# A change to a kernel

A Trainium2 kernel in raw Bass. Each change is traced through the code before it is run; then its result is given, and at the end why.

## The inputs

The reference program's inputs, by name, type and shape:

~~~text
x: float32 [100000, 64]
src: int32 [25000]
dst: int32 [25000]
edge_attr_16: float32 [25000, 16]
edge_attr_32: float32 [25000, 32]
edge_attr_4: float32 [25000, 4]
L0_gnn_W1: float32 [64, 80]
L0_gnn_W2: float32 [64, 64]
L0_gnn_attn: float32 [128]
L0_gnn_bias: float32 [64]
L1_gnn_w_l: float32 [3, 64, 64]
L1_gnn_b_l: float32 [3, 64]
L1_gnn_w_r: float32 [3, 64, 64]
L1_gnn_gamma: float32 [3, 64]
L1_gnn_beta: float32 [3, 64]
L1_gnn_w_res: float32 [64, 64]
L1_gnn_b_res: float32 [64]
L1_gnn_w_fc: float32 [64, 64]
L1_gnn_b_fc: float32 [64]
L2_gnn_W_msg: float32 [2, 132, 64]
L2_gnn_b_msg: float32 [2, 64]
L2_gnn_W_ih: float32 [2, 64, 192]
L2_gnn_W_hh: float32 [2, 64, 192]
L2_gnn_b_ih: float32 [2, 192]
L2_gnn_b_hh: float32 [2, 192]
L3_gnn_W1: float32 [160, 128]
L3_gnn_b1: float32 [128]
L3_gnn_W2: float32 [128, 64]
L3_gnn_b2: float32 [64]
L3_gnn_Wn: float32 [64, 64]
L3_gnn_bn: float32 [64]
~~~

## The kernel

This version passes the check below. Parts that the changes do not touch are left out, as marked.

~~~python
from contextlib import ExitStack
import concourse.bass as bass
from concourse import mybir
F32 = mybir.dt.float32
I32 = mybir.dt.int32
ALU = mybir.AluOpType
ACT = mybir.ActivationFunctionType
P = 128
D = 64
H = 2
COLS = 512
TILE = H * COLS
Q = COLS // P
B = 4
# ... lines 15 to 18 left out
def build(nc, a, out):
    N = a["x"].shape[0]
    E = a["src"].shape[0]
    TM = -(-N // TILE)
    TE = -(-E // TILE)
    SLOTS = TE * TILE
    LAST_E = E - (TE - 1) * TILE
    LAST_P = LAST_E // Q
    assert LAST_E % Q == 0 and LAST_E <= COLS and N < OUTSIDE and N % 8 == 0
# ... lines 28 to 36 left out
    PHASES = [
        ("src", TE, chain + saves),
# ... lines 39 to 50 left out
    STEP = {"src": (1, 2), "d0": (1, 2), "d1": (2, 1), "d2": (2, 1), "d3": (2, 1), "d4": (2, 1), "d5": (1, 1),
            "d6": (1, 0)}
    NODES = {ph: f"nodes_{ph}" for ph, (_, batches) in STEP.items() if batches}
    node_batch, n = {}, 0
    for ph, node_ph in NODES.items():
# ... lines 56 to 59 left out
        PHASES.append((node_ph, M * (n - node_batch[node_ph]), chain + norm(6) + save(7)))
# ... lines 61 to 75 left out
    ROUNDS = {"src": 10, "d0": 9, "d1": 3, "d2": 3, "d3": 4, "d4": 4, "d5": 5, "d6": 5, "nodes": 10}
# ... lines 77 to 84 left out
    GATHERS = {"src": 8, "d0": 16, "d1": 8, "d2": 8, "d3": 8, "d4": 8, "d5": 8, "d6": 16}
    STORES = {"src": 6, "d0": 2, "d1": 2, "d2": 2, "d3": 2, "d4": 2, "d5": 2}
# ... lines 87 to 95 left out
    with ExitStack() as ctx:
        def sb(name, shape, dt=F32):
            return ctx.enter_context(nc.sbuf_tensor(name, shape, dt))
        def dram(name, shape, dt=F32):
            return nc.dram_tensor(name, shape, dt, kind="Internal").ap()
        def sem(name):
            return ctx.enter_context(nc.semaphore(name))
        S = {k: sem(k) for k in count}
# ... lines 104 to 109 left out
        weights_in, zeroed, consts, prep_pe, prep_dve = (sem(n) for n in (
            "weights_in", "zeroed", "consts", "prep_pe", "prep_dve"))
        pad_filled, pad_put, ids_in, ids_ready, fills, iota_done, id_steps, ident_zero = (
            sem(n) for n in ("pad_filled", "pad_put", "ids_in", "ids_ready", "fills", "iota_done", "id_steps",
# ... lines 114 to 117 left out
        map_got = [sem(f"map_got{b}") for b in range(B)]
        dst_pad = dram("dst_pad", (P * (TE * 8 + 1),), I32)
        src_pad = dram("src_pad", (SLOTS,), I32)
        node_slot = dram("node_slot", (N, 1), I32)
        table = {l: dram(f"table{l}", (2 * SLOTS, D)) for l in range(1, 7)}
        state = {l: dram(f"state{l}", (TE * P, COLS)) for l in range(1, 7)}
        same_d = dram("same_d", (TE * P, COLS))
        degree_d = dram("degree_d", (TE * P, COLS))
        inv_degree_d = dram("inv_degree_d", (TE * P, COLS))
        def ring(name, edge, node=0, cols=COLS, dt=F32):
            tiles = [sb(f"{name}{b}", [P, cols], dt) for b in range(edge + node)]
            return tiles[:edge] * (B // edge) + tiles[edge:]
        rows, rows_o, X, Y = (ring(n, B, M) for n in ("rows", "rows_o", "X", "Y"))
        Z, R, W = (ring(n, M, M) for n in "ZRW")
        rows2, edges, SAME, DEG, MSG = (ring(n, B) for n in ("rows2", "edges", "SAME", "DEG", "MSG"))
        IDS = ring("IDS", B, 0, COLS + 1, I32)
        XS, EF, AG, DN, DC = (ring(n, 2) for n in ("XS", "EF", "AG", "DN", "DC"))
        MX = ring("MX", 2, 0, COLS + 1)
        carry = sb("carry", [P, 1])
        def banks(name):
            b = [ctx.enter_context(nc.psum_tensor(f"{name}{b}", [P, COLS], F32)) for b in range(4)]
            return b[:2] * 2 + b[2:]
        PA, PB = banks("PA"), banks("PB")
        NT = 10
        names = (["wr0", "wr1", "wr2", "wfc", "wl0", "wl1", "wl2", "wn", "w1x", "w1e", "w2", "wres"]
                 + [f"{n}{t}" for t in range(2) for n in ("msg_s", "msg_d", "msg_e", "ih_r", "ih_z", "ih_n",
                                                          "hh_r", "hh_z", "hh_n")])
        wraw = sb("wraw", [P, len(names), P])
        wat = {n: wraw[:, i, :] for i, n in enumerate(names)}
        wturned = sb("wturned", [P, NT, P])
        wcentred = sb("wcentred", [P, 9, P])
        wc = {n: wcentred[:, i, :] for i, n in enumerate(names[:8] + ["w2"])}
        w3s, w3d, w3e = sb("w3s", [P, P]), sb("w3d", [P, P]), sb("w3e", [P, P])
        w3o = sb("w3o", [P, D])
        ident, ones_block, mean_block, centre = (sb(n, [P, P]) for n in ("ident", "ones_block", "mean_block", "centre"))
        att_f, att_r = sb("att_f", [P, P]), sb("att_r", [P, P])
        ones = sb("ones", [P, COLS])
        eps = sb("eps", [P, 1])
        cols = ["bias0", "bl0", "bl1", "bl2", "bfc", "zero", "bn", "b3", "g0", "g1", "g2", "be0", "be1", "be2",
# ... lines 157 to 162 stand in the diff
        b1col = sb("b1col", [P, 1])
        gate_b = sb("gate_b", [P, 4])
        norm_bias = {0: 0, 1: 1, 2: 2, 3: 3, 4: 4, 5: 5, 6: 6, "6d": 7}
        ids = {n: sb(n, [P, TE * 8], I32) for n in
               ("dst_of", "dst_next", "src_of", "src_rows", "dst_row", "put_row", "slot1", "src_map", "dst_map",
                "src_slot", "dst_slot")}
        idf = sb("idf", [P, TE * 8])
        idf2 = sb("idf2", [P, TE * 8])
        fill = sb("fill", [P, 2, TE * 8 + 1], I32)
        zero_map = sb("zero_map", [80, N // 80], I32)
        gi = [sb(f"gi{b}", [P, 16], I32) for b in range(B)]
# ... lines 174 to 220 stand in the diff
            fours, batches = STEP[ph]
            pairs = [(t, range(0, 1))] if last else [(t + i * B, bs) for i in range(fours)
                                                     for bs in (range(0, 2), range(2, B))]
            if last:
                batches = min(batches, 1)
            fresh()
            edge = (None for at, bs in pairs for _ in edge_rounds(at, bs))
            node = (None for j in range(batches) for _ in node_rounds((t, j)))
            n_edge, n_node = (ROUNDS[ph] - 1) * len(pairs) + 1, (ROUNDS["nodes"] - 1) * batches + bool(batches)
            stretch = n_edge if last else n_node
            order = sorted([((i + 0.5) / n_edge, 0, i) for i in range(n_edge)]
                           + [((i + 0.6) / stretch, 1, i) for i in range(n_node)])
            for _, nodes, i in order:
                stream, count, rounds = (node, n_node, ROUNDS["nodes"]) if nodes else (edge, n_edge, ROUNDS[ph])
                next(stream)
                if 0 < i < count - 1 and i % (rounds - 1) == 0:
                    next(stream)
            assert next(edge, "over") == "over" and next(node, "over") == "over"
        def each_step(eng, ph, edge_rounds, node_rounds=None, peel=False, fresh=lambda: None):
            size = STEP[ph][0] * B
            if peel:
                take_turns(ph, 0, edge_rounds, node_rounds, fresh)
            with eng.Fori(size if peel else 0, TE - size, size) as t:
                take_turns(ph, t, edge_rounds, node_rounds, fresh)
            take_turns(ph, TE - 1, edge_rounds, node_rounds, fresh, last=True)
        def pair_size(t):
            return 1 if isinstance(t, int) and t == TE - 1 else 2
        def sem_of(ph, stage):
            return S[kind(ph, stage)]
        def per(ph):
            return NODE_INC if is_nodes(ph) else 1
        def node_place(ph, at, per_batch):
            t, j = at
            fours, batches = next(STEP[p] for p in NODES if NODES[p] == ph)
            assert per_batch * batches % (fours * B) == 0
            return t * (per_batch * batches // (fours * B)) + (node_batch[ph] + j) * per_batch
        def wait(eng, ph, stage, t, b):
            k = kind(ph, stage)
            if is_nodes(ph):
                eng.wait_ge(S[k], node_place(ph, t, NODE_INC * M * turns[ph, k])
                            + NODE_INC * (turn[ph, stage] * M + b - B + 1))
            else:
                eng.wait_ge(S[k], t * turns[ph, k] + (base[ph, k] + turns[ph, k] * (b // 2 * 2)
                                                      + turn[ph, stage] * pair_size(t) + b % 2 + 1))
        def wait_before(eng, ph, stage, t, b, back=B):
            k = kind(ph, stage)
            v = base[ph, k] + turns[ph, k] * (b // 2 * 2 - back) + turn[ph, stage] * 2 + b % 2 + 1
            assert v >= 1
            eng.wait_ge(S[k], t * turns[ph, k] + v)
        def wait_phase(eng, ph, stage):
            k = kind(ph, stage)
            eng.wait_ge(S[k], base[ph, k] + turns[ph, k] * tiles_of[ph])
        def settle(eng):
            eng.sem_inc(passed, 1)
        def wait_loaded(eng, ph, t, b):
            if is_nodes(ph):
                eng.wait_ge(loaded[b], node_place(ph, t, 16) + 16)
            else:
                eng.wait_ge(loaded[b], t * (4 * LOADS[ph]) + (before(LOADS, ph, b) + 16 * LOADS[ph]))
        def wait_gathered(eng, ph, t, b):
            eng.wait_ge(gathered[b], t * (4 * GATHERS[ph]) + (before(GATHERS, ph, b) + 16 * GATHERS[ph]))
        def wait_stored(eng, ph, t, b, k):
            if is_nodes(ph):
                eng.wait_ge(stored[b], node_place(ph, t, 16) + 1)
            else:
                eng.wait_ge(stored[b], t * (4 * STORES.get(ph, 0)) + (before(STORES, ph, b) + 16 * k + 1))
        def scan_place(ph, t, b, k):
            first, per_tile = scan_base[ph]
            if ph == "d0":
                return first + 16 * (b // 2) + 4 * (k // 2) * pair_size(t) + 4 * (b % 2) + 2 * (k % 2)
            return first + 2 * (per_tile * b + k)
        def wait_scans(eng, ph, t, b, k):
            eng.wait_ge(scanned, t * (2 * scan_base[ph][1]) + (scan_place(ph, t, b, k - 1) + 3))
        n_id_loads = 3 * H + 1
        @block.tensor
        def _(pe):
            mm = nc.tensor.matmul
            pe.wait_ge(weights_in, 16 * n_weight_dmas)
            pe.wait_ge(consts, 2)
# ... lines 300 to 305 stand in the diff
                bank = [PB[1], PA[2]][i // Q]
                mm(bank[:, (i % Q) * P:(i % Q + 1) * P], wturned[:, i, :], centre[:, :], start=True, stop=True)
            mm(PB[2][:, 0:P], wat["w2"], centre[:, :], start=True, stop=True)
            mm(PB[2][:, P:P + NC], centre[:, :], bias[:, 0:NC], start=True, stop=True).then_inc(prep_pe, 1)
            pe.wait_ge(prep_dve, 2)
            def turn_in(ph, t, b, src, bank, order, stage):
                for q in range(Q):
                    o = bank[b][:, q * P:(q + 1) * P] if order == "any" else bank[b][:, q::Q]
                    last = nc.tensor.transpose(o, src[b][:, q * P:(q + 1) * P], ident[:, :])
                last.then_inc(sem_of(ph, stage), per(ph))
            def turn_out(ph, t, bs, st, order, level, after):
                for b in bs:
                    wait(pe, ph, after, t, b)
                    for q in range(Q):
                        i = st[b][:, q * P:(q + 1) * P] if order == "any" else st[b][:, q::Q]
                        last = nc.tensor.transpose(PB[b][:, q * P:(q + 1) * P], i, ident[:, :])
                    last.then_inc(sem_of(ph, "turned_out"), per(ph))
            def variance(ph, t, bs, l):
                for b in bs:
                    wait(pe, ph, f"squared{l}", t, b)
                    mm(PB[b][:, :], mean_block[:, :], R[b][:, :], start=True, stop=True)\
                        .then_inc(sem_of(ph, "variance"), per(ph))
            def product(ph, t, bs, bank, pairs, stage, waits):
                for b in bs:
                    for w in waits:
                        wait(pe, ph, w, t, b)
                    for k, (w, st) in enumerate(pairs):
                        last = mm(bank[b][:, :], w, st[b][:, :], start=(k == 0), stop=(k == len(pairs) - 1))
                    last.then_inc(sem_of(ph, stage), per(ph))
            def norm_of(ph, t, bs, l, pairs, waits):
                product(ph, t, bs, PA, pairs, f"centred{l}", waits)
                variance(ph, t, bs, l)
            def sage_layer(ph, t, bs, i, waits, mean):
                st = X if i == 0 else Y
                pairs = [(wc[f"wr{i}"], st)] + ([(wc[f"wl{i}"], AG)] if mean else [])
                norm_of(ph, t, bs, 1 + i, pairs, waits + (["mean"] if mean else []))
                if i == 0:
                    product(ph, t, bs, PB, [(wat["wres"], X)], "residual_mm", ["logvar1"])
            def gates(ph, t, bs, r, st, waits, msg):
                m = lambda g: [(wat[f"ih_{g}{r}"], MSG)] if msg else []
                more = ["message_in"] if msg else []
                product(ph, t, bs, PA, [(wat[f"hh_r{r}"], st)] + m("r"), f"gate_r{r}", waits + more)
                product(ph, t, bs, PB, [(wat[f"hh_z{r}"], st)] + m("z"), f"gate_z{r}", [])
                for b in bs:
                    wait(pe, ph, f"sig_r{r}", t, b)
                    last = mm(PA[b][:, :], wat[f"hh_n{r}"], st[b][:, :], start=True, stop=True)
                    if msg:
                        wait(pe, ph, f"sig_z{r}", t, b)
                        last = mm(PB[b][:, :], wat[f"ih_n{r}"], MSG[b][:, :], start=True, stop=True)
                    last.then_inc(sem_of(ph, "gate_n"), per(ph))
            def chain(ph, t, bs, order, saving):
# ... lines 357 to 359 left out
                for b in bs:
                    (wait_loaded if is_nodes(ph) else wait_gathered)(pe, ph, t, b)
                    turn_in(ph, t, b, rows, PA, order, "turned_in")
# ... lines 363 to 375 left out
                norm_of(ph, t, bs, 4, [(wc["wfc"], Y), (centre[:, :], X)], ["added2"])
# ... lines 377 to 385 left out
                if is_nodes(ph):
                    norm_of(ph, t, bs, 6, [(wc["wn"], X)], ["normed5"])
# ... lines 388 to 393 left out
            each_step(pe, "src", lambda t, bs: chain("src", t, bs, "any", True), nodes_of("src"))
# ... lines 395 to 399 left out
            def turn_edge_inputs(ph, t, bs):
                for b in bs:
                    wait_gathered(pe, ph, t, b)
                    pb_free(ph, t, b)
                    turn_in(ph, t, b, rows2, PB, "edge", "turned_dst")
                    turn_in(ph, t, b, rows, PA, "edge", "turned_in")
                for b in bs:
                    wait(pe, ph, "src_in", t, b)
                    wait_loaded(pe, ph, t, b)
                    turn_in(ph, t, b, edges, PA, "edge", "turned_edge")
            def d0(t, bs):
                turn_edge_inputs("d0", t, bs)
                yield
                product("d0", t, bs, PA, [(wturned[:, 8, :], XS), (wturned[:, 9, :], EF)], "hidden_mm", ["edge_in"])
                yield
                product("d0", t, bs, PB, [(att_f[:, :], Z), (att_r[:, :], W)], "logits", ["leaky", "x_in"])
# ... lines 416 to 420 left out
                norm_of("d0", t, bs, 0, [(centre[:, :], X), (wc["w2"], AG)], ["mixed"])
# ... lines 422 to 424 left out
            phase_over("src", 6)
            each_step(pe, "d0", d0, nodes_of("d0"))
            def turn_src(ph, t, bs):
                for b in bs:
                    wait_gathered(pe, ph, t, b)
                    wait_loaded(pe, ph, t, b)
                    turn_in(ph, t, b, rows, PA, "edge", "turned_in")
            def sage_phase(ph, i):
                def rounds(t, bs):
# ... lines 434 to 437 left out
                    if i == 2:
                        norm_of(ph, t, bs, 4, [(wc["wfc"], Y), (centre[:, :], X)], ["added2"])
# ... lines 440 to 447 left out
            def gru_phase(ph, r):
                st = X if r == 0 else Y
                def rounds(t, bs):
                    turn_src(ph, t, bs)
                    for b in bs:
                        pb_free(ph, t, b)
                        turn_in(ph, t, b, edges, PB, "edge", "turned_edge")
# ... lines 455 to 457 left out
                    product(ph, t, bs, PA, [(wat[f"msg_s{r}"], AG), (wat[f"msg_d{r}"], W), (wat[f"msg_e{r}"], EF)],
# ... lines 459 to 476 left out
            def d6(t, bs):
                turn_edge_inputs("d6", t, bs)
                yield
                for b in bs:
                    wait(pe, "d6", "x_in", t, b)
                    wait(pe, "d6", "edge_in", t, b)
                    for h, bank in enumerate((PA, PB)):
                        r = slice(h * D, h * D + D)
                        mm(bank[b][:, :], w3s[r, :], XS[b][r, :], start=True, stop=False)
                        mm(bank[b][:, :], w3d[r, :], Y[b][r, :], start=False, stop=False)
                        last = mm(bank[b][:, :], w3e[r, :], EF[b][r, :], start=False, stop=True)
                    last.then_inc(S["hidden_mm"], 1)
                yield
                for b in bs:
                    wait(pe, "d6", "hidden_relu0", t, b)
                    mm(PA[b][0:D, :], w3o[:, :], Z[b][:, :], start=True, stop=True)
                    wait(pe, "d6", "hidden_relu1", t, b)
                    mm(PA[b][D:P, :], w3o[:, :], W[b][:, :], start=True, stop=True).then_inc(S["message"], 1)
                yield
                norm_of("d6", t, bs, 6, [(wc["wn"], X), (centre[:, :], AG)], ["mean"])
# ... lines 497 to 501 left out
        def _(act):
# ... lines 503 to 513 left out
            def norm_of(ph, t, bs, l, bias_id=None):
                log_exp_tables()
                c = norm_bias[l if bias_id is None else bias_id]
                per_tile(ph, t, bs, f"squared{l}", [f"centred{l}"],
                         lambda b: fn(R[b][:, :], PA[b][:, :], ACT.Square, bias=bcent[:, c:c + 1]))
                per_tile(ph, t, bs, f"logvar{l}", [f"variance{l}"],
                         lambda b: fn(R[b][:, :], PB[b][:, :], ACT.Ln, bias=eps[:, :]))
# ... lines 521 to 524 left out
            def gates(ph, t, bs, r, msg):
                tables["log_exp"] = False
                per_tile(ph, t, bs, f"sig_r{r}", [f"gate_r{r}"],
                         lambda b: fn(R[b][:, :], PA[b][:, :], ACT.Sigmoid, bias=gate_b[:, 2 * r:2 * r + 1]))
                per_tile(ph, t, bs, f"sig_z{r}", [f"gate_z{r}"],
                         lambda b: fn(Z[b][:, :], PB[b][:, :], ACT.Sigmoid, bias=gate_b[:, 2 * r + 1:2 * r + 2]))
                per_tile(ph, t, bs, f"tanh{r}", ["reset_sum" if msg else f"reset{r}"],
                         lambda b: fn(R[b][:, :], R[b][:, :], ACT.Tanh, bias=bcol[f"ih_n{r}"]))
            def rows_out(ph, t, bs, level, k):
                for b in bs:
# ... lines 535 to 539 left out
                    fn(rows_o[b][:, :], PB[b][:, :], ACT.Copy).then_inc(sem_of(ph, "rows_out"), per(ph))
            act.wait_ge(zeroed, 1)
            for to, from_ in weight_loads[1::2]:
                nc.scalar.dma_start(to, from_).then_inc(weights_in, 16)
            act.wait_ge(prep_dve, 3)
            def chain(ph, t, bs, saving):
# ... lines 546 to 548 left out
                per_tile(ph, t, bs, "x_in", ["turned_in"], lambda b: fn(X[b][:, :], PA[b][:, :], ACT.Copy))
# ... lines 550 to 575 left out
            each_step(act, "src", lambda t, bs: chain("src", t, bs, True), nodes_of("src"), fresh=fresh)
            def edge_inputs(ph, t, bs, dst):
                per_tile(ph, t, bs, "src_in", ["turned_in"], lambda b: fn(XS[b][:, :], PA[b][:, :], ACT.Copy))
                for b in bs:
# ... lines 580 to 582 left out
                    fn(dst[b][:, :], PB[b][:, :], ACT.Copy).then_inc(S["x_in"], 1)
                per_tile(ph, t, bs, "edge_in", ["turned_edge"], lambda b: fn(EF[b][:, :], PA[b][:, :], ACT.Copy))
# ... lines 585 to 627 left out
            def gru_phase(ph, r):
                def rounds(t, bs):
                    yield
                    per_tile(ph, t, bs, "message_in", ["message"], lambda b: fn(MSG[b][:, :], PA[b][:, :], ACT.Copy))
                    yield
                    gates(ph, t, bs, r, True)
                    yield
                    if r == 1:
                        norm_of(ph, t, bs, 5)
                        yield
                    rows_out(ph, t, bs, 5 + r, 0)
                    yield
                each_step(act, ph, rounds, nodes_of(ph), fresh=fresh)
            gru_phase("d4", 0)
            gru_phase("d5", 1)
            def d6(t, bs):
                edge_inputs("d6", t, bs, Y)
                yield
                for h, (bank, hid) in enumerate(((PA, Z), (PB, W))):
                    per_tile("d6", t, bs, f"hidden_relu{h}", ["hidden_mm"],
                             lambda b: fn(hid[b][:, :], bank[b][:, :], ACT.Relu, bias=b1col[:, :]))
                yield
                yield
                norm_of("d6", t, bs, 6, "6d")
                yield
                rows_out("d6", t, bs, 7, 0)
                yield
            each_step(act, "d6", d6, peel=True, fresh=fresh)
        @block.vector
        def _(dve):
            v = nc.vector
            dve.wait_ge(zeroed, 1)
            v.memset(ones_block[:, :], 0.0).then_inc(consts, 1)
            v.memset(ones[:, :], 1.0)
            v.memset(eps[:, :], EPS)
            dve.wait_ge(consts, 1)
            for h in range(H):
                last = v.memset(ones_block[h * D:h * D + D, h * D:h * D + D], 1.0)
            last.then_inc(id_steps, 1)
            dve.wait_ge(id_steps, 1)
            v.tensor_scalar(mean_block[:, :], ones_block[:, :], 1.0 / D, None, ALU.mult).then_inc(id_steps, 1)
# ... lines 669 to 675 stand in the diff
            v.tensor_tensor(bias[:, i:i + 1], bcol["bn"], bcol["b2"], ALU.add)
# ... lines 677 to 687 stand in the diff
            v.tensor_copy(wcentred[:, 8, :], PB[2][:, 0:P])
            v.tensor_copy(bcent[:, :], PB[2][:, P:P + NC]).then_inc(prep_dve, 1)
            for b in range(2):
                for buf in (MX, DN, AG, EF):
                    v.memset(buf[b][:, :], 0.0)
            for b in range(B):
                v.memset(DEG[b][:, :], 0.0)
                last = v.memset(edges[b][:, :], 0.0)
            last.then_inc(prep_dve, 1)
            g = lambda n: ids[n][:, :]
            dve.wait_ge(ids_in, 16 * n_id_loads)
            dve.wait_ge(iota_done, 1)
            v.tensor_tensor(idf[:, :], g("dst_of"), g("dst_next"), ALU.is_equal)
            v.tensor_scalar(g("dst_row"), g("dst_of"), 0.0, None, ALU.max).then_inc(ids_ready, 1)
            dve.wait_ge(ids_ready, 1)
            v.scalar_tensor_tensor(g("put_row"), idf[:, :], float(OUTSIDE), g("dst_of"), ALU.mult, ALU.add)\
                .then_inc(ids_ready, 1)
            def norm_of(ph, t, bs, l, dst, bias_id=None):
                c = norm_bias[l if bias_id is None else bias_id]
                for b in bs:
                    wait(dve, ph, f"rstd{l}", t, b)
                    v.scalar_tensor_tensor(dst[b][:, :], PA[b][:, :], bcent[:, c:c + 1], R[b][:, :], ALU.add, ALU.mult)\
                        .then_inc(sem_of(ph, "normed"), per(ph))
            def sage_layer(ph, t, bs, i):
                norm_of(ph, t, bs, 1 + i, Z)
                for b in bs:
                    wait(dve, ph, f"normed{1 + i}", t, b)
                    v.tensor_scalar(Z[b][:, :], Z[b][:, :], bcol[f"g{i}"], bcol[f"be{i}"], ALU.mult, ALU.add)\
                        .then_inc(sem_of(ph, "scaled_norm"), per(ph))
                if i == 0:
                    for b in bs:
                        wait(dve, ph, f"scaled_norm{i}", t, b)
                        v.tensor_scalar(Z[b][:, :], Z[b][:, :], 0.0, bcol["bres"], ALU.max, ALU.add)\
                            .then_inc(sem_of(ph, "relu"), per(ph))
                for b in bs:
                    if i == 0:
                        wait(dve, ph, "relu", t, b)
                        wait(dve, ph, "residual_mm", t, b)
                        op = v.tensor_tensor(Y[b][:, :], PB[b][:, :], Z[b][:, :], ALU.add)
                    else:
                        wait(dve, ph, f"scaled_norm{i}", t, b)
                        op = v.scalar_tensor_tensor(Y[b][:, :], Z[b][:, :], 0.0, Y[b][:, :], ALU.max, ALU.add)
                    op.then_inc(sem_of(ph, "added"), per(ph))
            def gates(ph, t, bs, r, msg):
                st = X if r == 0 else Y
                tmp = Y if r == 0 else W
                for b in bs:
                    wait(dve, ph, f"gate_n{r}", t, b)
                    v.scalar_tensor_tensor(R[b][:, :], PA[b][:, :], bcol[f"hh_n{r}"], R[b][:, :], ALU.add, ALU.mult)\
                        .then_inc(sem_of(ph, "reset"), per(ph))
                if msg:
                    for b in bs:
                        wait(dve, ph, f"reset{r}", t, b)
                        v.tensor_tensor(R[b][:, :], PB[b][:, :], R[b][:, :], ALU.add).then_inc(sem_of(ph, "reset_sum"), per(ph))
# ... lines 742 to 747 left out
                for b in bs:
                    wait(dve, ph, f"scaled{r}", t, b)
                    v.tensor_tensor(Y[b][:, :], tmp[b][:, :], R[b][:, :], ALU.add).then_inc(sem_of(ph, "hidden"), per(ph))
            def sum_x(ph, t, bs):
                for b in bs:
                    wait(dve, ph, "hidden1", t, b)
                    v.tensor_tensor(Y[b][:, :], Y[b][:, :], X[b][:, :], ALU.add).then_inc(sem_of(ph, "summed"), per(ph))
# ... lines 755 to 777 left out
            each_step(dve, "src", lambda t, bs: chain("src", t, bs), nodes_of("src"))
            def scan(ph, t, b, k, dst, decay, data, op0=ALU.mult, op1=ALU.add, shift=0):
                scans = scan_base[ph][1]
                last = COLS - 1 + shift
                for h in range(H):
                    r, other = slice(h * D, h * D + D), slice((1 - h) * D, (1 - h) * D + D)
# ... lines 784 to 786 left out
                    v.tensor_copy(carry[r, :], from_[other, last:last + 1]).then_inc(carried, 1)
# ... lines 788 to 790 left out
            def d0(t, bs):
# ... lines 792 to 799 left out
                for b in bs:
                    wait(dve, ph, "hidden_mm", t, b)
                    wait(dve, ph, "x_in", t, b)
                    v.tensor_scalar(Z[b][:, :], PA[b][:, :], 0.01, None, ALU.mult).then_inc(S["small_slope"], 1)
                    v.scalar_tensor_tensor(W[b][:, :], X[b][:, :], 0.01, X[b][:, :], ALU.mult, ALU.max)
                    wait(dve, ph, "small_slope", t, b)
                    v.tensor_tensor(Z[b][:, :], PA[b][:, :], Z[b][:, :], ALU.max).then_inc(S["leaky"], 1)
                    wait(dve, ph, "same", t, b)
                    v.tensor_scalar(R[b][:, :], SAME[b][:, :], -1.0, BIG, ALU.add, ALU.mult).then_inc(S["penalty"], 1)
                yield
                for i in range(2):
                  if i < len(bs):
# ... lines 812 to 814 left out
                    scan(ph, t, b, 0, MX, R, lambda b: PB[b], ALU.add, ALU.max, shift=1)
                    wait_scans(dve, ph, t, b, 1)
                    for h in range(H):
                        r, other = slice(h * D, h * D + D), slice((1 - h) * D, (1 - h) * D + D)
                        from_ = MX[(b - 1) % B] if h == 0 else MX[b]
                        last = v.tensor_copy(MX[b][r, 0:1], from_[other, COLS:COLS + 1])
                    last.then_inc(S["max_before"], 1)
                    v.tensor_tensor(R[b][:, :], PB[b][:, :], MX[b][:, 1:COLS + 1], ALU.subtract)\
# ... lines 823 to 853 left out
            v.tensor_scalar(idf2[:, :], g("slot1"), float(SLOTS), None, ALU.add).then_inc(ids_ready, 1)
# ... lines 855 to 857 left out
            v.scalar_tensor_tensor(g("src_slot"), g("src_map"), -1.0, idf2[:, :], ALU.add, ALU.add)
            v.tensor_scalar(g("dst_slot"), g("dst_map"), -1.0, 0.0, ALU.add, ALU.max).then_inc(ids_ready, 1)
            def gather_scan(ph, t, bs, invert):
                for b in bs:
                    wait_loaded(dve, ph, t, b)
                    wait(dve, ph, "turned_in", t, b)
                    scan(ph, t, b, 0, AGS, SAME, lambda b: PA[b])
# ... lines 865 to 881 left out
            def gru_phase(ph, r):
                st = X if r == 0 else Y
                def rounds(t, bs):
                    for b in bs:
# ... lines 886 to 889 left out
                        scan(ph, t, b, 0, AG, SAME, lambda b: PA[b])
                        wait(dve, ph, "turned_edge", t, b)
                        scan(ph, t, b, 1, EF, SAME, lambda b: PB[b])
# ... lines 893 to 903 left out
            for b in range(B):
                last = v.memset(edges[b][:, :].rearrange("p (s f) -> p s f", f=D)[:, :, 4:5], 1.0)
            last.then_inc(ones_set, 1)
            gru_phase("d4", 0)
            gru_phase("d5", 1)
            def d6(t, bs):
                yield
                yield
                for b in bs:
                    wait_loaded(dve, "d6", t, b)
                    wait(dve, "d6", "message", t, b)
                    scan("d6", t, b, 0, AGS, SAME, lambda b: PA[b])
# ... lines 916 to 923 left out
        def _(sp):
# ... lines 925 to 931 left out
            for to, from_ in weight_loads[::2]:
                dma(to, from_).then_inc(weights_in, 16)
# ... lines 934 to 950 left out
            dma(src_pad[0:E].rearrange("(a c) -> a c", a=8), a["src"].rearrange("(a c) -> a c", a=8))\
                .then_inc(pad_put, 16)
            sp.wait_ge(pad_put, 32)
            for name, src, off in (("dst_of", dst_pad, 1), ("dst_next", dst_pad, 2), ("src_of", src_pad, 0)):
                v = src[off:off + SLOTS].rearrange("(g h p q) -> h p g q", h=H, p=P, q=Q)
                for h in range(H):
                    dma(ids[name][:, :].rearrange("p (g h q) -> p g h q", h=H, q=Q)[:, :, h, :], v[h]).then_inc(ids_in, 16)
# ... lines 958 to 976 left out
            def each_step_of_sp(ph, load, store, ready, stores_before):
# ... lines 978 to 982 left out
                def step(t):
                    for i in range(fours):
# ... lines 985 to 992 left out
                        last = isinstance(at, int) and at == TE - 1 - B
                        load(at + B, range(0, 1 if last else 2))
# ... lines 995 to 1005 left out
            def store_level(ph, t, b, level, order):
# ... lines 1007 to 1011 left out
                else:
                    for h in range(H):
                        to = table[level][bass.ds((t + b) * TILE + h * COLS, COLS), :]
                        dma(to.rearrange("(p q) f -> p q f", q=Q),
                            rows_o[b][:, :].rearrange("p (q h f) -> p q h f", h=H, q=Q)[:, :, h, :]).then_inc(stored[b], 16)
            def src_stores(t, bs):
                for level in range(1, 7):
                    for b in bs:
                        store_level("src", t, b, level, "any")
            each_step_of_sp("src", lambda t, bs: None, src_stores, lambda: None, None)
            def load_edges(t, b, attr):
                w = attr.shape[1]
                to = edges[b][:, :].rearrange("p (q h f) -> p q h f", h=H, q=Q)
                short = isinstance(t, int) and t + b == TE - 1
                for h in range(H):
                    if short:
                        from_ = attr[(TE - 1) * TILE:E, :].rearrange("(p q) f -> p q f", q=Q)
                        dma(to[0:LAST_P, :, h, 0:w], from_).then_inc(loaded[b], 16)
                    else:
                        from_ = attr[bass.ds((t + b) * TILE + h * COLS, COLS), :].rearrange("(p q) f -> p q f", q=Q)
                        dma(to[:, :, h, 0:w], from_).then_inc(loaded[b], 16)
            def load_d0(t, bs):
                for b in bs:
                    wait_before(sp, "d0", "turned_out1", t, b)
                    settle(sp)
                    for h in range(H):
                        ids_of = dst_pad[bass.ds((t + b) * TILE + h * COLS, COLS + 1)]
                        dma(IDS[b][h * D:h * D + D, :],
                            ids_of.rearrange("(o c) -> o c", o=1).to_broadcast([D, COLS + 1])).then_inc(loaded[b], 16)
# ... lines 1041 to 1049 left out
            wait_phase(sp, "src", "turned_out6")
            sp.wait_ge(prep_dve, 3)
            each_step_of_sp("d0", load_d0, store_d0, lambda: None, "src")
# ... lines 1053 to 1055 left out
                    for b in bs:
                        wait_before(sp, ph, f"turned_out{level}", t, b)
                        settle(sp)
                        if keep is not None:
                            sp.wait_ge(kept[b], t * (4 * KEEPS[ph]) + (1 + before(KEEPS, ph, b)))
                            settle(sp)
                        for from_, buf in loads:
                            dma(buf[b][:, :], from_[tile_rows(t + b), :]).then_inc(loaded[b], 16)
                        if attr is not None:
                            load_edges(t, b, attr)
                def store(t, bs):
                    if keep is not None:
                        for b in bs:
                            wait(sp, ph, after, t, b)
                            settle(sp)
                            dma(state[level][tile_rows(t + b), :], keep[b][:, :]).then_inc(kept[b], 16)
                            store_level(ph, t, b, level, "edge")
                each_step_of_sp(ph, load, store, lambda: phase_over(*ready), ready[0])
            def phase_over(ph, level):
                wait_phase(sp, ph, f"turned_out{level}")
                for b in range(B):
                    sp.wait_ge(kept[b], 1 + before(KEEPS, ph, b) + 16 * KEEPS[ph] * slot_uses(ph, b))
            phase("d1", ("d0", 1), [(state[1], X), (same_d, SAME), (inv_degree_d, DEG)], None, 2, Y)
            phase("d2", ("d1", 2), [(state[2], Y), (same_d, SAME), (inv_degree_d, DEG)], None, 3, Y)
            phase("d3", ("d2", 3), [(state[1], X), (state[3], Y), (same_d, SAME), (inv_degree_d, DEG)], None, 4, X)
            phase("d4", ("d3", 4), [(state[4], X), (same_d, SAME), (degree_d, DEG)], a["edge_attr_4"], 5, Y)
            phase("d5", ("d4", 5), [(state[4], X), (state[5], Y), (same_d, SAME), (degree_d, DEG)],
                  a["edge_attr_4"], 6, X)
            phase("d6", ("d5", 6), [(state[6], X), (same_d, SAME), (inv_degree_d, DEG)], a["edge_attr_32"], 7, None)
            for b in range(B):
                sp.wait_ge(stored[b], before(STORES, "d6", b) + 1)
            for b in range(B, B + M):
                sp.wait_ge(stored[b], 16 * (TM // M) + 1)
        @block.gpsimd
        def _(gp):
            g = nc.gpsimd
            for s in kept + stored + [map_copied, scanned]:
                gp.sem_inc(s, 1)
            g.memset(fill[:, 0, :], -1).then_inc(fills, 1)
# ... lines 1095 to 1101 stand in the diff
            g.affine_select(out=ident[:, :], in_=ident[:, :], compare_op=ALU.not_equal, fill=1.0, base=0,
                            pattern=[[-1, P]], channel_multiplier=1).then_inc(zeroed, 1)
            g.iota(ids["slot1"][:, :], [[TILE, TE], [COLS, H], [1, Q]], base=1, channel_multiplier=Q)\
                .then_inc(iota_done, 1)
            def stage_ids(at, b, t, per_tile, done, pairs):
                settle(gp)
                for to, name in pairs:
                    g.tensor_copy(to, ids[name][:, bass.ds((at + b) * 8, 8)]).then_inc(staged, 1)
                gp.wait_ge(staged, t * per_tile + done)
                settle(gp)
            def column_of(idx, k):
                return bass.IndirectOffsetOnAxis(ap=idx[:, k:k + 1], axis=0)
            def each_batch(body):
                with gp.Fori(0, TE - B, B) as t:
                    body(t, B)
                body(TE - 1, 1)
            def put_tile(at, j, staged_then):
                b = j % B
                if not (isinstance(at, int) and at + j < B):
                    gp.wait_ge(map_put[b], at * (16 * 8 // B) + 16 * 8 * (j // B))
                stage_ids(at, j, *staged_then, [(mi[b][:, 0:8], "put_row"), (gv[b][:, 0:8], "slot1")])
                for k in range(8):
                    g.indirect_dma_start(node_slot, column_of(mi[b], k), gv[b][:, k:k + 1], None,
                                         bounds_check=N - 1, oob_is_err=False).then_inc(map_put[b], 16)
            def get_tile(at, j, staged_then):
                b = j % B
                gp.wait_ge(map_copied, at * 2 + (2 * B * (j // B) + 1))
                stage_ids(at, j, *staged_then, [(mi[b][:, 0:8], "src_of"), (mi[b][:, 8:16], "dst_row")])
                for k in range(16):
                    g.indirect_dma_start(gv[b][:, k:k + 1], None, node_slot, column_of(mi[b], k))\
                        .then_inc(map_got[b], 16)
            def copy_tile(at, j):
                b = j % B
                gp.wait_ge(map_got[b], at * (16 * 16 // B) + 16 * 16 * (j // B + 1))
                settle(gp)
                for k, name in enumerate(("src_map", "dst_map")):
                    g.tensor_copy(ids[name][:, bass.ds((at + j) * 8, 8)], gv[b][:, 8 * k:8 * k + 8])\
                        .then_inc(map_copied, 1)
            def gather_tile(ph, sources, t, b, per_tile, done):
                if not (isinstance(t, int) and ph == "src" and t == 0):
                    gp.wait_ge(gathered[b], t * (4 * GATHERS[ph]) + before(GATHERS, ph, b))
                    if ph == "src":
# ... lines 1144 to 1146 left out
                stage_ids(t, b, t, per_tile, done, [(gi[b][:, 8 * k:8 * k + 8], s[0]) for k, s in enumerate(sources)])
                for k, (name, from_, to, order) in enumerate(sources):
                    for j in range(8):
                        c = j if order == "any" else (j % Q) * H + j // Q
                        g.indirect_dma_start(to[b][:, c * D:c * D + D], None, from_, column_of(gi[b], 8 * k + j))\
                            .then_inc(gathered[b], 16)
            HALF = (TE - 1) // 2
            def src_tile(t, b, done):
                gather_tile("src", [("src_rows", a["x"], rows, "any")], t, b, 5, done)
# ... lines 1156 to 1175 left out
            for b in range(B):
                gp.wait_ge(map_put[b], 16 * 8 * slot_uses("src", b))
# ... lines 1178 to 1186 left out
            wait_phase(gp, "src", "turned_in")
# ... lines 1188 to 1201 left out
            def last_gather(t, b, n):
                gp.wait_ge(gathered[b], t * (4 * GATHERS["d6"]) + (before(GATHERS, "d6", b)))
                wait_before(gp, "d6", "turned_in", t, b)
                for k, (name, from_, to, order) in enumerate(sources):
# ... lines 1206 to 1208 left out
                for k, (name, from_, to, order) in enumerate(sources):
                    for j in range(8):
                        c = (j % Q) * H + j // Q
                        g.indirect_dma_start(to[b][:, c * D:c * D + D], None, from_, column_of(gi[b], 8 * k + j))\
                            .then_inc(gathered[b], 16)
            def last_scatter(t, b, n):
# ... lines 1215 to 1220 left out
                for j in range(8):
                    c = (j % Q) * H + j // Q
                    g.indirect_dma_start(out, column_of(gv[b], j), rows_o[b][:, c * D:c * D + D], None,
# ... lines 1224 to 1249 left out
def kernel(**inputs):
# ... lines 1251 to 1254 left out
    arrays = {name: np.ascontiguousarray(x) for name, x in inputs.items()}
    aps = {name: nc.dram_tensor(f"in_{name}", x.shape, mybir.dt.from_np(x.dtype), kind="ExternalInput").ap()
           for name, x in arrays.items()}
    out = nc.dram_tensor("out", arrays["x"].shape, mybir.dt.from_np(arrays["x"].dtype), kind="ExternalOutput").ap()
    build(nc, aps, out)
    result = run_bass_kernel_spmd(nc, [{f"in_{name}": x for name, x in arrays.items()}], core_ids=[0])
    return result.results[0]["out"]
~~~

## The check

Each version is built for the chip and then run in the instruction-level simulator with its race detector on. The run must end, and the outputs must be finite and agree with the reference within bounds. A version can fail by a data race, a semaphore race, a deadlock, NaN or inf, wrong values, a read of memory that it has not written, or a refusal by the build. The simulator fills memory that was never written with NaN and refuses most reads of bytes that still belong to an earlier tile.

## Change 1, to the kernel above

~~~diff
--- before.py
+++ after.py
@@ -157,6 +157,7 @@
                 "bres", "att_f", "att_r", "ih_r0", "ih_z0", "ih_n0", "hh_r0", "hh_z0", "hh_n0",
                 "ih_r1", "ih_z1", "ih_n1", "hh_r1", "hh_z1", "hh_n1", "b2"]
         bias = sb("bias", [P, 32])
+        bias_rows = sb("bias_rows", [32, P])
         bcol = {n: bias[:, i:i + 1] for i, n in enumerate(cols)}
         NC = 8
         bcent = sb("bcent", [P, NC])
@@ -174,47 +175,44 @@
         gv = [sb(f"gv{b}", [P, 16], I32) for b in range(B)]
         mi = [sb(f"mi{b}", [P, 16], I32) for b in range(B)]
         weight_loads = []
-        def load_block(name, src, row=0, k=D):
+        def load_block(name, src, row=0):
+            k, n, f = src.shape
+            i = names.index(name)
             for h in range(H):
-                weight_loads.append((wraw[h * D + row:h * D + row + k, names.index(name), h * D:h * D + src.shape[-1]],
-                                     src))
-        for i in range(3):
-            load_block(f"wr{i}", a["L1_gnn_w_r"][i])
-            load_block(f"wl{i}", a["L1_gnn_w_l"][i])
-        load_block("wfc", a["L1_gnn_w_fc"])
-        load_block("wn", a["L3_gnn_Wn"])
-        load_block("w1x", a["L0_gnn_W1"][:, 0:D])
-        load_block("w1e", a["L0_gnn_W1"][:, D:])
-        load_block("w2", a["L0_gnn_W2"])
-        load_block("wres", a["L1_gnn_w_res"])
+                weight_loads.append((wraw[h * D + row:h * D + row + k, i:i + n, h * D:h * D + f], src))
+        one = lambda x: x.rearrange("k (n f) -> k n f", n=1)
+        load_block("wr0", a["L1_gnn_w_r"].rearrange("n k f -> k n f"))
+        load_block("wl0", a["L1_gnn_w_l"].rearrange("n k f -> k n f"))
+        load_block("wfc", one(a["L1_gnn_w_fc"]))
+        load_block("wn", one(a["L3_gnn_Wn"]))
+        load_block("w1x", one(a["L0_gnn_W1"][:, 0:D]))
+        load_block("w1e", one(a["L0_gnn_W1"][:, D:]))
+        load_block("w2", one(a["L0_gnn_W2"]))
+        load_block("wres", one(a["L1_gnn_w_res"]))
         for t in range(2):
             m = a["L2_gnn_W_msg"][t]
-            load_block(f"msg_s{t}", m[0:D, :])
-            load_block(f"msg_d{t}", m[D:2 * D, :])
-            load_block(f"msg_e{t}", m[2 * D:, :], 0, 4)
-            load_block(f"msg_e{t}", a["L2_gnn_b_msg"][t:t + 1, :], 4, 1)
-            for k, g in enumerate("rzn"):
-                load_block(f"ih_{g}{t}", a["L2_gnn_W_ih"][t][:, k * D:k * D + D])
-                load_block(f"hh_{g}{t}", a["L2_gnn_W_hh"][t][:, k * D:k * D + D])
+            load_block(f"msg_s{t}", m[0:2 * D, :].rearrange("(n k) f -> k n f", n=2))
+            load_block(f"msg_e{t}", one(m[2 * D:, :]))
+            load_block(f"msg_e{t}", one(a["L2_gnn_b_msg"][t:t + 1, :]), 4)
+            load_block(f"ih_r{t}", a["L2_gnn_W_ih"][t].rearrange("k (n f) -> k n f", n=3))
+            load_block(f"hh_r{t}", a["L2_gnn_W_hh"][t].rearrange("k (n f) -> k n f", n=3))
         w3 = a["L3_gnn_W1"]
         for h in range(H):
             weight_loads += [(w3s[h * D:h * D + D, :], w3[0:D, :]), (w3d[h * D:h * D + D, :], w3[D:2 * D, :]),
                              (w3e[h * D:h * D + 32, :], w3[2 * D:, :])]
         weight_loads.append((w3o[:, :], a["L3_gnn_W2"]))
-        column = lambda x: x.rearrange("(f o) -> f o", o=1)
-        weight_loads.append((b1col[:, :], column(a["L3_gnn_b1"])))
-        vectors = {"bias0": a["L0_gnn_bias"], "bfc": a["L1_gnn_b_fc"], "bres": a["L1_gnn_b_res"],
-                   "bn": a["L3_gnn_bn"], "b2": a["L3_gnn_b2"],
-                   "att_f": a["L0_gnn_attn"][0:D], "att_r": a["L0_gnn_attn"][D:2 * D]}
-        for i in range(3):
-            vectors |= {f"bl{i}": a["L1_gnn_b_l"][i], f"g{i}": a["L1_gnn_gamma"][i], f"be{i}": a["L1_gnn_beta"][i]}
+        weight_loads.append((b1col[:, :], a["L3_gnn_b1"].rearrange("(f n) -> f n", n=1)))
+        matrix = lambda x, n=1: x.rearrange("(n f) -> n f", n=n)
+        vectors = {"bias0": matrix(a["L0_gnn_bias"]), "bfc": matrix(a["L1_gnn_b_fc"]),
+                   "bres": matrix(a["L1_gnn_b_res"]), "bn": matrix(a["L3_gnn_bn"]), "b2": matrix(a["L3_gnn_b2"]),
+                   "att_f": matrix(a["L0_gnn_attn"], 2), "bl0": a["L1_gnn_b_l"], "g0": a["L1_gnn_gamma"],
+                   "be0": a["L1_gnn_beta"]}
         for t in range(2):
-            for k, g in enumerate("rzn"):
-                vectors |= {f"ih_{g}{t}": a["L2_gnn_b_ih"][t][k * D:k * D + D],
-                            f"hh_{g}{t}": a["L2_gnn_b_hh"][t][k * D:k * D + D]}
-        for name, vec in vectors.items():
+            vectors |= {f"ih_r{t}": matrix(a["L2_gnn_b_ih"][t], 3), f"hh_r{t}": matrix(a["L2_gnn_b_hh"][t], 3)}
+        for name, rows_of in vectors.items():
+            i, n = cols.index(name), rows_of.shape[0]
             for h in range(H):
-                weight_loads.append((bias[h * D:h * D + D, cols.index(name):cols.index(name) + 1], column(vec)))
+                weight_loads.append((bias_rows[i:i + n, h * D:h * D + D], rows_of))
         n_weight_dmas = len(weight_loads)
         block = ctx.enter_context(nc.Block())
         def take_turns(ph, t, edge_rounds, node_rounds, fresh, last=False):
@@ -300,6 +298,7 @@
             for i in range(NT):
                 bank = [PA[0], PB[0], PA[1]][i // Q]
                 last = nc.tensor.transpose(bank[:, (i % Q) * P:(i % Q + 1) * P], wraw[:, i, :], ident[:, :])
+            last = nc.tensor.transpose(PA[B][:, 0:32], bias_rows[:, :], ident[0:32, 0:32])
             last.then_inc(prep_pe, 1)
             pe.wait_ge(prep_dve, 1)
             for i in range(8):
@@ -669,7 +668,13 @@
             dve.wait_ge(id_steps, 2)
             dve.wait_ge(zeroed, 2)
             v.tensor_tensor(centre[:, :], ident[:, :], mean_block[:, :], ALU.subtract).then_inc(consts, 1)
-            dve.wait_ge(weights_in, 16 * n_weight_dmas)
+            dve.wait_ge(prep_pe, 1)
+            v.tensor_copy(bias[:, :], PA[B][:, 0:32]).then_inc(id_steps, 1)
+            dve.wait_ge(id_steps, 3)
+            v.tensor_copy(wturned[:, 0:Q, :], PA[0][:, :].rearrange("p (a b) -> p a b", a=Q))
+            v.tensor_copy(wturned[:, 8:NT, :], PA[1][:, 0:2 * P].rearrange("p (a b) -> p a b", a=2))
+            v.tensor_copy(wturned[:, Q:7, :], PB[0][:, 0:3 * P].rearrange("p (a b) -> p a b", a=3))
+            v.tensor_tensor(wturned[:, 7, :], PB[0][:, 3 * P:4 * P], ident[:, :], ALU.add).then_inc(prep_dve, 1)
             v.tensor_scalar(att_f[:, :], ones_block[:, :], bcol["att_f"], None, ALU.mult)
             v.tensor_scalar(att_r[:, :], ones_block[:, :], bcol["att_r"], None, ALU.mult)
             i = cols.index("b3")
@@ -677,11 +682,6 @@
             for r in range(2):
                 for k, g in enumerate("rz"):
                     v.tensor_tensor(gate_b[:, 2 * r + k:2 * r + k + 1], bcol[f"ih_{g}{r}"], bcol[f"hh_{g}{r}"], ALU.add)
-            dve.wait_ge(prep_pe, 1)
-            v.tensor_copy(wturned[:, 0:Q, :], PA[0][:, :].rearrange("p (a b) -> p a b", a=Q))
-            v.tensor_copy(wturned[:, 8:NT, :], PA[1][:, 0:2 * P].rearrange("p (a b) -> p a b", a=2))
-            v.tensor_copy(wturned[:, Q:7, :], PB[0][:, 0:3 * P].rearrange("p (a b) -> p a b", a=3))
-            v.tensor_tensor(wturned[:, 7, :], PB[0][:, 3 * P:4 * P], ident[:, :], ALU.add).then_inc(prep_dve, 1)
             dve.wait_ge(prep_pe, 2)
             v.tensor_copy(wcentred[:, 0:Q, :], PB[1][:, :].rearrange("p (a b) -> p a b", a=Q))
             v.tensor_copy(wcentred[:, Q:8, :], PA[2][:, :].rearrange("p (a b) -> p a b", a=Q))
@@ -1095,7 +1095,7 @@
             g.memset(fill[:, 1, :], 0).then_inc(fills, 1)
             g.memset(zero_map[:, :], 0).then_inc(fills, 1)
             g.memset(wraw[:, :, :], 0.0)
-            g.memset(bias[:, :], 0.0)
+            g.memset(bias_rows[:, :], 0.0)
             g.memset(w3e[:, :], 0.0).then_inc(zeroed, 1)
             g.memset(ident[:, :], 0.0).then_inc(ident_zero, 1)
             gp.wait_ge(ident_zero, 1)
~~~

### Trace

1. Inventory of the diff.
- Hunk 1 adds the SBUF tensor `bias_rows` [32, P], 512 bytes per partition.
- Hunk 2 rewrites `load_block` to take a `k n f` source and fill `n` neighbouring slices of `wraw`. Vectors become rows of `bias_rows` instead of columns of `bias`. `n_weight_dmas` is recomputed from the list.
- Hunk 3 (PE) adds a transpose of `bias_rows` into `PA[B][:, 0:32]`, and the `prep_pe` increment moves onto it.
- Hunk 4 (DVE) replaces the `weights_in` wait by `prep_pe` 1, adds the copy PSUM to `bias` with `id_steps`, and moves the four `wturned` instructions and the `prep_dve` increment ahead of the `att_f` block.
- Hunk 5 removes those four instructions and the wait from their old place.
- Hunk 6 (gpsimd) zeroes `bias_rows` instead of `bias`.

2. Do the `wraw` slices match the names? `names` has wr0..wr2 at 0..2, wfc 3, wl0..wl2 at 4..6, wn 7, w1x 8, w1e 9, w2 10, wres 11. For t=0 it has msg_s 12, msg_d 13, msg_e 14, ih_r, ih_z, ih_n at 15..17 and hh at 18..20. `load_block("wr0", ...)` with n=3 fills 0..2, and "wl0" fills 4..6. `m[0:2 * D, :]` split as `(n k) f`, n=2, sends rows 0..63 to msg_s and 64..127 to msg_d. `k (n f)`, n=3, sends column blocks to r, z, n in that order, the same as `k * D:k * D + D` did. msg_e takes 4 rows at row 0, then one bias row at row 4. In every destination the partitions are dim 0 with k entries, so the rule that partitions come from dim 0 holds.

3. Do the rows match `cols`? The indices are: bias0 0, bl0..2 at 1..3, bfc 4, zero 5, bn 6, b3 7, g 8..10, be 11..13, bres 14, att_f 15, att_r 16, ih_*0 17..19, hh_*0 20..22, ih_*1 23..25, hh_*1 26..28, b2 29. The blocks `bl0` (3 rows), `g0`, `be0`, `att_f` (2 rows) and `ih_r{t}`, `hh_r{t}` (3 rows each) land on exactly these. Thirty rows are used of 32; rows 5, 7, 30 and 31 stay zero from the memset. Both halves h=0 and h=1 are filled, so each transposed column repeats its vector on both partition halves, as before.

4. Is `bias_rows` initialised before the loads? `g.memset(bias_rows[:, :], 0.0)` stands before `g.memset(w3e...)` with `.then_inc(zeroed, 1)`, and ACT issues its loads after `act.wait_ge(zeroed, 1)`. The SP wait lies in left-out lines 925 to 931 and is untouched. PE waits `weights_in >= 16 * n_weight_dmas`, and the two slices `[::2]` and `[1::2]` cover the whole list, so the full total is reached only when every load has landed.

5. Is the new transpose legal? `bias_rows` is [32, 128], the identity is `ident[0:32, 0:32]`, and the output is [128, 32] fp32. The contraction is 32 and both operands start at partition 0. `PA = b[:2] * 2 + b[2:]`, so PA[4] is the physical tensor PA2. The other preparation transposes use PA[0], PB[0] and PA[1], so this bank is fresh. 32 fp32 columns fit one bank. Matmuls complete in program order per the Trainium skill's "TensorE: Matmul & The Clock Gate", so one increment on the last transpose covers all eleven.

6. Does DVE hang on the new waits? It needs `prep_pe` 1. PE needs `consts` 2, and the second `consts` increment is on `centre`, issued before DVE's wait. `id_steps` goes 1 (ones_block), 2 (mean_block), 3 (bias copy), so `dve.wait_ge(id_steps, 3)` is satisfied by the copy. No printed line increments it elsewhere. `prep_dve` still reaches 1, 2, 3 in the same order. There is no cycle.

7. Does the lost `weights_in` wait on DVE matter? PE passed it before its transposes, and `prep_pe` carries that order to DVE. ACT's `b1col` read comes after `prep_dve` 3 and inherits it. Readers of `bias` on DVE (`att_f`, `gate_b`) come after `id_steps` 3, so the scalar operands are not stale.

8. Are the PSUM banks reused safely? After `prep_dve` 1, PE writes PB[1] (physical PB1), PA[2] (physical PA0) and PB[2] (physical PB0). The DVE reads of PA[0] and PB[0] are all issued no later than the `prep_dve` increment, whose instruction is the last of them. That holds.

9. What did the moved increment formerly cover? In the old order DVE ran `att_f`, `att_r`, `bias[:, i:i + 1] = bn + b2`, the `gate_b` sums, then `wait_ge(prep_pe, 1)`, the `wturned` copies and finally `.then_inc(prep_dve, 1)`. The first `prep_dve` value therefore followed the b3 write. In the new order the sequence is bias copy, `wturned` copies, `.then_inc(prep_dve, 1)`, then `att_f`, `att_r`, then
`v.tensor_tensor(bias[:, i:i + 1], bcol["bn"], bcol["b2"], ALU.add)` with i = 7.

10. Who reads column 7 on another engine? PE, after `pe.wait_ge(prep_dve, 1)`, issues eight centring matmuls, the w2 matmul and
`mm(PB[2][:, P:P + NC], centre[:, :], bias[:, 0:NC], ...).then_inc(prep_pe, 1)`.
NC is 8, so it reads columns 0..7, including 7. Between the `prep_dve` wait and this read there is no further wait in the printed PE code. DVE's next wait is `dve.wait_ge(prep_pe, 2)`, after the b3 write, so it does not hold that write back. Neither engine's access is ordered against the other: DVE's write of `bias[:, 7]` follows the increment PE waited for, and PE's read precedes the increment DVE waits for next.

11. Is the value used? `norm_bias["6d"]` is 7, so `bcent` column 7 serves phase d6. If PE read first, the column would hold the transposed zero row and d6 would lack its bias. If DVE wins in time, the values come out right, yet the two accesses remain unordered. The other late writes, `att_f`, `att_r` and `gate_b`, are read by PE and ACT only after `prep_dve` 2 or 3, which follow them.

12. Weighing. Layout, counts, legality and banks close. The open fault is the DVE write of `bias[:, 7:8]` against the PE read of `bias[:, 0:8]`, both in preparation and present on every schedule as an unordered pair. A race detector should report it ahead of any value comparison; wrong values depend on timing and rank below. The forecast is a data race.

Verdict before the run: it fails with a data race (chance of passing: 4 in 100).

### Result

The version failed with a data race.

~~~text
RaceCondition: Single-core race (core 0)
READ(bias) without proper synchronization with prior op WRITE(bias) which is DVE instruction #15, but this READ is only synchronized with DVE instructions through #12.
Prior Instruction I-8527 : DVE TensorTensor out=[dt.float32@bias_set+7:[[32, 128], [1, 1]]] in=[dt.float32@bias_set+6:[[32, 128], [1, 1]], dt.float32@bias_set+29:[[32, 128], [1, 1]]] op=AluOpType.add 
Current Instruction I-75 :  PE Matmult out=[dt.float32@PB0_set+128:[[512, 128], [1, 8]]] in=[dt.float32@bias_set:[[32, 128], [1, 8]], dt.float32@centre_set:[[128, 128], [1, 128]]] start_tensor_calc=True stop_tensor_calc=True tile_size=(128, 128) tile_position=(0, 0)  update:S[prep_pe]++1
~~~

## Trying a fix

Steps 9 and 10 found this. DVE instruction #15 is the b3 write, `bias_set+7` from columns 6 and 29; #12 is the `wturned[:, 7, :]` addition that raises `prep_dve` to 1. PE's I-75 reads eight columns of `bias` after waiting only for that.

~~~diff
--- before.py
+++ after.py
@@ -672,4 +672,6 @@
             v.tensor_copy(bias[:, :], PA[B][:, 0:32]).then_inc(id_steps, 1)
             dve.wait_ge(id_steps, 3)
+            i = cols.index("b3")
+            v.tensor_tensor(bias[:, i:i + 1], bcol["bn"], bcol["b2"], ALU.add)
             v.tensor_copy(wturned[:, 0:Q, :], PA[0][:, :].rearrange("p (a b) -> p a b", a=Q))
             v.tensor_copy(wturned[:, 8:NT, :], PA[1][:, 0:2 * P].rearrange("p (a b) -> p a b", a=2))
@@ -678,6 +680,4 @@
             v.tensor_scalar(att_f[:, :], ones_block[:, :], bcol["att_f"], None, ALU.mult)
             v.tensor_scalar(att_r[:, :], ones_block[:, :], bcol["att_r"], None, ALU.mult)
-            i = cols.index("b3")
-            v.tensor_tensor(bias[:, i:i + 1], bcol["bn"], bcol["b2"], ALU.add)
             for r in range(2):
                 for k, g in enumerate("rz"):
~~~

The b3 write now follows the wait for the bias copy and precedes the instruction that raises `prep_dve` to 1, so PE's read is ordered after it. No count, wait or allocation changes. `att_f`, `att_r` and `gate_b` stay behind that increment, but `prep_dve` 2 or 3 covers their readers. The remaining risk is a second fault in the new loads or in left-out lines, which the race hid; the names, rows and banks all match, so it is small. Chance of passing: 93 in 100.

The patched version passed the check.

The run confirms, in the simulator and not on a chip, that the order from the b3 write to PE's read was what the check lacked. The patch cures the fault and keeps all of change 1. The first `prep_dve` increment now also follows one add of one column. By the same rule the add could stand directly before the `wturned[:, 7, :]` instruction (not run).

## Why change 1 failed

The message supplies the rule: a semaphore increment covers only the DVE instructions up to the one that carries it. Before change 1 the increment stood behind the add in DVE's queue. The Trainium skill's architecture overview says engines run in parallel and synchronise only through semaphores. On a chip PE could therefore read the old zero column, and d6 would lose its bias (not run).

The trace in hindsight. The forecast was right. Steps 9 and 10 decided it, and they hold. Step 3 is false in "Thirty rows are used of 32": `vectors` loads 28 rows, since rows 5, 7, 30 and 31 get no load; thirty is the number of names in `cols`. The pass of the patched version settles, for the simulator, the layout, transpose and bank doubts of steps 2 to 8. Step 4 rested partly on the left-out SP wait, as it says. Step 11's missing d6 bias was not run. No second fault showed.

To carry over. When an instruction carrying a semaphore increment moves up its queue, list each read and write it used to follow. Check whether an engine that relies on the increment writes bytes of those reads, or reads or writes bytes of those writes, down to single columns of a slice, or in PSUM touches the same bank and quadrant at all, before another wait orders the two.
